# A change to a kernel

A Trainium2 kernel in raw Bass. Each change is traced through the code before it is run; then its result is given, and at the end why.

## The inputs

From the reference program:

~~~python
kernel_name = 'mk_audio_tower_d2_tok_audfeat512_r4_db443b'
~~~

The reference program's inputs, by name, type and shape:

~~~text
x: float32 [8, 4096, 128]
L0_tok_W: float32 [1, 128]
L0_tok_b: float32 [1]
L0_attn_ln_w: float32 [128]
L0_attn_Wc: float32 [128, 64]
L0_attn_Wqkv: float32 [64, 384]
L0_attn_Wreso: float32 [64, 16]
L0_attn_qn_w: float32 [32]
L0_attn_kn_w: float32 [32]
L0_attn_Wg: float32 [64, 128]
L0_attn_head_decay: float32 [4]
L0_attn_temperature: float32 [1]
L0_attn_Wp: float32 [128, 128]
L0_attn_mem_w: float32 [128]
L0_ffn_Wr: float32 [128, 8]
L0_ffn_br: float32 [8]
L0_ffn_W1: float32 [8, 128, 512]
L0_ffn_b1: float32 [8, 512]
L0_ffn_W2: float32 [8, 512, 128]
L0_ffn_b2: float32 [8, 128]
L1_attn_video_embeds: float32 [128, 64, 128]
L1_attn_Wq: float32 [128, 128]
L1_attn_bq: float32 [128]
L1_attn_Wk: float32 [128, 128]
L1_attn_bk: float32 [128]
L1_attn_Wv: float32 [128, 128]
L1_attn_bv: float32 [128]
L1_attn_Wo: float32 [128, 128]
L1_attn_bo: float32 [128]
L1_ffn_router_w: float32 [128, 8]
L1_ffn_w1: float32 [8, 128, 512]
L1_ffn_b1: float32 [8, 512]
L1_ffn_w2: float32 [8, 512, 128]
L1_ffn_b2: float32 [8, 128]
L1_ffn_gamma: float32 [8, 128]
L1_ffn_beta: float32 [8, 128]
~~~

## The kernel

This version passes the check below. Parts that the changes do not touch are left out, as marked.

~~~python
from contextlib import ExitStack
import numpy as np
import concourse.bass as bass
from concourse import mybir
F32 = mybir.dt.float32
F32R = mybir.dt.float32r
BF16 = mybir.dt.bfloat16
I32 = mybir.dt.int32
U32 = mybir.dt.uint32
ALU = mybir.AluOpType
ACT = mybir.ActivationFunctionType
X = mybir.AxisListType.X
ds = bass.ds
P = 128
B, S, D = 8, 4096, 128
BLOCK, TOP = 128, 16
L = S // BLOCK * TOP
N = B * L
G = N // P
TB = L // P
LAT, H0, DH0 = 64, 4, 32
V1 = DH0 + 1
QKV = 3 * D + 4 * H0
E, F = 8, 512
FC = F // P
VID, FR, H1, DH1 = 128, 64, 2, 64
KEYS = VID * FR
KC = 512
# ... lines 29 to 34 stand in the diff
def shape_constants():
    p = np.arange(P)
    block = np.zeros((P, H0, V1))
# ... lines 38 to 45 left out
    cols = {
# ... lines 47 to 52 left out
        "steps": pos + 1.0,
        "blockrow": np.stack([p * BLOCK, (p + P) * BLOCK], 1),
        "descend": row(E - e),
# ... lines 56 to 61 stand in the diff
    for k, v in cols.items():
        at[k] = slice(off, off + v.shape[1])
        off += v.shape[1]
    return at, np.concatenate(list(cols.values()), 1).astype(np.float32)
AT, CONSTANTS = shape_constants()
class Steps:
    def __init__(self, engine, semaphore):
        self.engine, self.semaphore, self.base, self.k = engine, semaphore, 0, 0
    def mark(self, instruction):
        instruction.then_inc(self.semaphore, 1)
# ... lines 72 to 77 stand in the diff
    def turn(self, i, per):
        self.outer, self.per = self.base + self.k, per
        self.base, self.k = self.outer + i * per, 0
    def end(self, turns):
        assert self.k == self.per, (self.k, self.per)
        self.base, self.k = self.outer + turns * self.per, 0
class Kept:
    def __init__(self, nc, ctx, has):
        def sb(n, s, d=F32):
            return ctx.enter_context(nc.sbuf_tensor(n, s, d))
        self.consts = sb("consts", [P, CONSTANTS.shape[1]])
        self.hidden = sb("hidden", [P, G, D])
        self.keys = sb("keys", [P, H1 * KEYS], F32R)
        self.values = sb("values", [P, H1, KEYS // P, DH1])
        self.wq2 = sb("wq2", [P, H1, P])
        self.wo2 = sb("wo2", [P, 2, D])
        self.bq2 = sb("bq2", [P, H1])
# ... lines 95 to 102 stand in the diff
    return pool.tensor_tensor(out, square, K.const("minus_half").to_broadcast([P, square.shape[1]]), ALU.pow)
def column(vector):
    return vector.rearrange("(p a) -> p a", a=1)
def everywhere(vector, width):
    return vector.rearrange("(a n) -> a n", a=1).to_broadcast([P, width])
def allocators(nc, ctx, phase):
    return (lambda n, s, d=F32: ctx.enter_context(nc.sbuf_tensor(f"{phase}_{n}", s, d)),
            lambda n, s, d=F32: ctx.enter_context(nc.psum_tensor(f"{phase}_{n}", s, d)),
            lambda n: ctx.enter_context(nc.semaphore(f"{phase}_{n}")))
def clear_semaphores(nc, first, last):
    with nc.Block() as block:
        @block.gpsimd
# ... lines 115 to 145 stand in the diff
        CT = 8
        TURNS = BLOCK // CT // 4
# ... lines 148 to 155 left out
        rows = sb("rows", [P, 2, TOP], U32)
# ... lines 157 to 164 left out
        psT = ps("psT", [P, 2, KC])
# ... lines 166 to 175 left out
        rows_chosen, rows_out, rows_back = sem("rows_chosen"), sem("rows_out"), sem("rows_back")
# ... lines 177 to 179 left out
        ident = K.const("ident")
        per_token = [P, 2 * CT, D]
        with nc.Block() as block:
# ... lines 183 to 300 left out
            def _(pe):
# ... lines 302 to 307 left out
                with pe.Fori(0, TURNS) as it:
                    for s in range(4):
# ... lines 310 to 325 left out
                        mm.then_inc(values_ready, 1)
        clear_semaphores(nc, consts_in, rows_back)
def zero_dram(sp, K, zeros, done):
    for k, tiles in SLOT_TILES.items():
        view = K.routed_dram[k].rearrange("(n p) d -> p n d", p=P)
        for j in range(0, tiles, E):
            sp.dma_start(view[:, j:j + E, :], zeros[:]).then_inc(done, 16)
def retention(nc, a, K):
    with ExitStack() as ctx:
        sb, _, sem = allocators(nc, ctx, "retention")
# ... lines 336 to 346 left out
        latent_done, qkv_ready, qkv_copied = sem("latent_done"), sem("qkv_ready"), sem("qkv_copied")
        gate_ready, gate_done = sem("gate_ready"), sem("gate_done")
# ... lines 349 to 362 stand in the diff
            latT = sb1("latT", [LAT, L])
            sg = sb1("sg", [P, G, H0, 4])
            dph, amp = sb1("dph", [P, G, H0]), sb1("amp", [P, G, H0])
            rate = sb1("rate", [P, 4, H0])
            cld = sb1("cld", [P, TB, H0])
            half_pi = sb1("half_pi", [P, 1])
            psT = ps1("psT", [P, L])
# ... lines 370 to 372 left out
            zeroed, zeros_set = sem("routed_zeroed"), sem("zeros_set")
            square_ready, root_ready = sem("xn_square_ready"), sem("xn_root_ready")
            weights_ready, act_gates = sem("ret_weights_ready"), sem("act_gates")
            NW = 10
            with nc.Block() as block:
                @block.sync
                def _(sp):
# ... lines 380 to 385 left out
                    sp.dma_start(memw[:], column(a["L0_attn_mem_w"])).then_inc(s_const, 16)
                    sp.dma_start(qkw[:, 0, :], everywhere(a["L0_attn_qn_w"], DH0)).then_inc(s_const, 16)
                    sp.dma_start(qkw[:, 1, :], everywhere(a["L0_attn_kn_w"], DH0)).then_inc(s_const, 16)
                    sp.dma_start(temp[:], everywhere(a["L0_attn_temperature"], 1)).then_inc(s_const, 16)
                    sp.dma_start(hd[:], everywhere(a["L0_attn_head_decay"], H0)).then_inc(s_const, 16)
                    sp.wait_ge(zeros_set, 1)
                    zero_dram(sp, K, zeros, zeroed)
                    sp.wait_ge(zeroed, 16 * sum(SLOT_TILES.values()) // E)
                @block.gpsimd
                def _(pool):
                    pool.memset(zeros[:], 0.0).then_inc(zeros_set, 1)
                    with pool.Fori(0, B) as b:
                        pool.wait_ge(square_ready, b + 1)
                        pool.wait_ge(xn_ready, b)
                        inverse_root(pool, K, sc[:, 1, :], sc[:, 0, :]).then_inc(root_ready, 1)
                @block.vector
                def _(dve):
                    steps = Steps(dve, s_a)
                    dve.wait_ge(s_const, 16 * 11)
                    dve.tensor_scalar(wc[:], wc[:], lnw[:, 0:1], None, ALU.mult).then_inc(weights_ready, 1)
                    dve.tensor_scalar(wp[:], wp[:], memw[:, 0:1], None, ALU.mult).then_inc(weights_ready, 1)
                    with dve.Fori(0, B) as b:
# ... lines 408 to 414 stand in the diff
                        dve.tensor_scalar(sc[:, 0, :], mv[:, :, 1], 1.0 + RMS_EPS, LN_EPS * RMS_EPS, ALU.mult, ALU.add).then_inc(square_ready, 1)
                        dve.wait_ge(root_ready, b + 1)
                        dve.wait_ge(xnT_ready, b)
                        for i in range(TB):
                            ins = dve.tensor_scalar(xn[:, i, :], K.hidden[:, ds(b * TB + i, 1), :].rearrange("p a d -> p (a d)"),
                                                    mv[:, i, 0:1], sc[:, 1, i:i + 1], ALU.subtract, ALU.mult)
                        ins.then_inc(xn_ready, 1)
# ... lines 422 to 443 left out
                    steps.then(dve.tensor_tensor(cld[:], K.const("steps")[:, :, None].to_broadcast([P, TB, H0]),
                                                 rate[:, 0:1, :].to_broadcast([P, TB, H0]), ALU.mult))
# ... lines 446 to 495 left out
        with ExitStack() as inner:
# ... lines 497 to 525 left out
            with nc.Block() as block:
# ... lines 527 to 619 left out
                def _(pe):
# ... lines 621 to 635 left out
                    def back(b, i):
# ... lines 637 to 647 left out
                        pe.transpose(psO[:, 0:P], o[:], ident).then_inc(oT_ready, 1)
# ... lines 649 to 657 left out
def route_and_mix(nc, a, K, top, out=None):
    last = top == 2
# ... lines 660 to 663 left out
    tiles = SLOT_TILES[top]
    phase = f"moe{top}"
    with ExitStack() as ctx:
        sb, ps, sem = allocators(nc, ctx, phase)
        ident = K.const("ident")
# ... lines 669 to 671 left out
        b2 = sb("b2", [P, E, D])
        slots = sb("slots", [P, top, G], U32)
        share = sb("share", [P, 2, G])
        owner = sb("owner", [1, tiles], I32)
        if last:
            gamma, beta = sb("gamma", [P, E, D]), sb("beta", [P, E, D])
        weights_in, bias_set = sem("weights_in"), sem("bias_set")
        weights_landed = 16 * ((3 if last else 2) + 3 + FC)
# ... lines 680 to 686 stand in the diff
            logits = sbr("logits", [P, G, E])
            picked = [sbr(f"picked{k}", [P, G, E]) for k in range(top)]
            work, equal = sbr("work", [P, G, E]), sbr("equal", [P, G, E])
# ... lines 690 to 693 left out
            count, first, end = sbr("count", [P, E]), sbr("first", [P, E]), sbr("end", [P, E])
            pairs = sbr("pairs", [P, E, E])
            place = sbr("place", [P, G])
# ... lines 697 to 709 stand in the diff
                    sp.dma_start(router[:], a[names["router"]]).then_inc(weights_in, 16)
                    if last:
                        sp.dma_start(gamma[:].rearrange("p e d -> p (e d)"), everywhere(a["L1_ffn_gamma"].rearrange("e d -> (e d)"), E * D)).then_inc(weights_in, 16)
                        sp.dma_start(beta[:].rearrange("p e d -> p (e d)"), everywhere(a["L1_ffn_beta"].rearrange("e d -> (e d)"), E * D)).then_inc(weights_in, 16)
                    else:
                        sp.dma_start(router_bias[:], everywhere(a["L0_ffn_br"], E)).then_inc(weights_in, 16)
                    sp.dma_start(w1[:], a[names["w1"]].rearrange("e d f -> d e f")).then_inc(weights_in, 16)
                    sp.dma_start(w2[:], a[names["w2"]].rearrange("e (c p) d -> p e c d", p=P)).then_inc(weights_in, 16)
                    sp.dma_start(b2[:].rearrange("p e d -> p (e d)"), everywhere(a[names["b2"]].rearrange("e d -> (e d)"), E * D)).then_inc(weights_in, 16)
                    for c in range(FC):
                        sp.dma_start(b1[:, c, :], a[names["b1"]][:, c * P:(c + 1) * P].rearrange("e p -> p e"),
# ... lines 721 to 742 stand in the diff
                    pool.wait_ge(routed, 16 * top * G)
# ... lines 744 to 762 stand in the diff
                        pe.matmul(psC[:, (g + 1) * E:G * E].rearrange("p (g e) -> p g e", e=E), all_ones[:],
                                  picks[:, g:g + 1, :].to_broadcast([P, G - 1 - g, E]), start=False, stop=(g == G - 2), skip_group_check=True)
                    for g in range(G):
                        mm = pe.matmul(psN[:, 0:E], all_ones[:], picks[:, g, :], start=(g == 0), stop=(g == G - 1))
                    mm.then_inc(ranks_ready, 1)
                @block.vector
                def _(dve):
                    if last:
# ... lines 771 to 791 stand in the diff
                    for k in range(top):
                        steps.then(dve.tensor_reduce(peak[:, k, :], scores[:], X, ALU.max))
# ... lines 794 to 800 left out
                    if last:
                        dve.tensor_tensor(share[:, 0, :], peak[:, 1, :], peak[:, 0, :], ALU.subtract).then_inc(peaks_apart, 1)
                    steps.mark(dve.tensor_copy(before[:], K.const("before")))
                    steps.mark(dve.memset(all_ones[:], 1.0))
                    steps.wait()
                    if last:
                        dve.tensor_tensor(picks[:], picked[0][:], picked[1][:], ALU.add).then_inc(picks_ready, 1)
                        dve.wait_ge(gates_exped, 1)
# ... lines 809 to 811 left out
                    else:
                        dve.tensor_copy(picks[:], picked[0][:]).then_inc(picks_ready, 1)
                    dve.wait_ge(ranks_ready, 1)
# ... lines 815 to 817 left out
                    steps.then(dve.tensor_tensor(pairs[:], count[:, None, :].to_broadcast([P, E, E]),
                                                 K.const("earlier").rearrange("p (e f) -> p e f", e=E), ALU.mult))
                    steps.then(dve.tensor_reduce(first[:], pairs[:], X, ALU.add))
                    steps.then(dve.tensor_tensor(end[:], first[:], count[:], ALU.add))
# ... lines 822 to 827 stand in the diff
                        dve.tensor_copy(slots[:, k, :], place[:]).then_inc(slots_ready, 1)
                        dve.wait_ge(slots_ready, k + 1)
                    steps.then(dve.tensor_tensor(passed[:], K.const("slot")[0:1, 0:tiles, None].to_broadcast([1, tiles, E]),
                                                 end[0:1, None, :].to_broadcast([1, tiles, E]), ALU.is_ge))
# ... lines 832 to 847 stand in the diff
            result_out = [sem(f"result_out{i}") for i in range(RING // PAIR)]
            rowsT_ready, rowsT_copied = sem("rowsT_ready"), sem("rowsT_copied")
            hid_ready, hid_copied, hidT_ready, hidT_done = sem("hid_ready"), sem("hid_copied"), sem("hidT_ready"), sem("hidT_done")
            mixed_ready, result_ready, mix_steps = sem("mixed_ready"), sem("result_ready"), sem("mix_steps")
            square_ready, root_ready = sem("mix_square_ready"), sem("mix_root_ready")
            turns = tiles // RING
            MARKS = 6 if last else 0
            def slot_rows(ap, t):
                return ap[ds(t * P, PAIR * P), :].rearrange("(n p) d -> p n d", p=P)
            def expert(engine, t):
                return engine.value_load(owner[0:1, ds(t, 1)], min_val=0, max_val=E - 1)
            def experts(engine, first, n):
                return [expert(engine, first + k) for k in range(n)]
            with nc.Block() as block:
                @block.sync
# ... lines 863 to 890 stand in the diff
                        pe.matmul(psH[:, s % 2, :], rowsT[:, s % 2, :], w1[:].rearrange("p e f -> p (e f)")[:, ds(e * F, F)],
# ... lines 892 to 898 stand in the diff
                            mm = pe.transpose(psF[:, s % 2, c * P:(c + 1) * P], hid[:, s % 2, c * P:(c + 1) * P], ident)
                        mm.then_inc(hidT_ready, 1)
                    def second_product(t, s, e, bank_used):
                        pe.wait_ge(hidT_done, t + 1)
                        if bank_used:
                            pe.wait_ge(result_ready, t - 1)
                        for c in range(FC):
                            mm = pe.matmul(psY[:, s % 2, 0:D], hidT[:, s % 2, c * P:(c + 1) * P],
                                           w2[:].rearrange("p e c d -> p (e c d)")[:, ds(e * (FC * D) + c * D, D)],
                                           start=(c == 0), stop=(c == FC - 1))
                        mm.then_inc(mixed_ready, 1)
                    def turn(first, it, opening, closing):
                        begin = 0 if opening else -2
# ... lines 912 to 935 left out
                def _(act):
                    def rows_copy(t, s):
                        act.wait_ge(rowsT_ready, t + 1)
                        act.activation(rowsT[:, s % 2, :], psX[:, 0:P], ACT.Copy).then_inc(rowsT_copied, 1)
                    def activate(t, s, e):
# ... lines 941 to 945 left out
                        ins.then_inc(hidT_done, 1)
# ... lines 947 to 962 left out
                def _(dve):
                    steps = Steps(dve, mix_steps)
                    def hidden_copy(t, s):
                        dve.wait_ge(hid_ready, t + 1)
# ... lines 967 to 1044 stand in the diff
        ident = K.const("ident")
        qT = sb("normT", [P, (B + 1) * L])
        mixed = sb("mixed", [P, G, D])
        norm_ready, normT_ready, normT_copied = sem("norm_ready"), sem("normT_ready"), sem("normT_copied")
        with ExitStack() as inner:
            sbn, psn, _ = allocators(nc, inner, "crossnorm")
            norm = LayerNorm(nc, inner, "crossnorm")
            psT = psn("psT", [P, 2, L])
            tail_set = sem("tail_set")
            with nc.Block() as block:
# ... lines 1055 to 1081 stand in the diff
                            act.wait_ge(normT_ready, b + 1)
                            act.activation(qT[:, ds(b * L, L)], psT[:, s, :], ACT.Copy).then_inc(normT_copied, 1)
        with ExitStack() as inner:
# ... lines 1085 to 1092 left out
            psL, psT = psa("psL", [P, TB, KC]), psa("psT", [P, 2, KC])
# ... lines 1094 to 1096 left out
            logits_ready, maxima_ready, shifted, exped = sem("logits_ready"), sem("maxima_ready"), sem("shifted"), sem("exped")
# ... lines 1098 to 1126 left out
                    def step(u, s, head, key, earlier):
                        pe.wait_ge(normalised, u + 1)
                        for k in range(SUB):
                            mm = pe.transpose(psT[:, s % 2, k * P:(k + 1) * P], weights[:, s, k * P:(k + 1) * P], ident)
                        mm.then_inc(transposed, 1)
                        logits(head, s, key)
                        pe.wait_ge(maxima_ready, u + 4)
                        shift((s + 3) % TB)
                        if earlier:
                            pe.wait_ge(copied, u)
                            mix(*earlier)
# ... lines 1138 to 1183 left out
                    def step(u, s):
                        maximum(s, u + 4)
                        reciprocal((s + 2) % TB, u + 2)
                        total((s + 3) % TB, u + 3)
# ... lines 1188 to 1217 left out
                    def step(u, s):
                        copy(s, u)
                        exponential((s + 3) % TB, u + 3)
# ... lines 1221 to 1236 left out
                def _(pool):
                    with pool.Fori(0, B * H1 * NKC) as n:
                        for s in range(TB):
                            pool.wait_ge(scales_ready, n * TB + s + 1)
                            w = videos(weights[:, s, :])
                            pool.tensor_tensor(w, w, scales[:, s, :, None].to_broadcast([P, VC, FR]), ALU.mult).then_inc(normalised, 1)
# ... lines 1243 to 1252 left out
                def _(pool):
                    with pool.Fori(0, B // 2) as it:
                        for s in range(2):
                            b = it * 2 + s
                            pool.wait_ge(mixedT_ready, it * 2)
                            pool.tensor_copy(stage[:, s], mixed[:, ds(b * TB, TB), :]).then_inc(staged, 1)
                            rows = K.hidden[:, ds(b * TB, TB), :]
                            pool.tensor_tensor(rows, rows, K.bo_all[:, None, :].to_broadcast([P, TB, D]), ALU.add).then_inc(bias_added, 1)
# ... lines 1261 to 1279 left out
                def _(act):
                    with act.Fori(0, B // 2) as it:
                        for s in range(2):
                            act.wait_ge(mixedT_ready, it * 2 + s + 1)
                            act.activation(mixedT[:, s], psT[:, s, :].rearrange("p (r side) -> p side r", side=2), ACT.Copy).then_inc(mixedT_copied, 1)
                @block.vector
                def _(dve):
                    with dve.Fori(0, B // 2) as it:
                        for s in range(2):
                            b = it * 2 + s
                            dve.wait_ge(bias_added, b + 1)
                            dve.wait_ge(out_ready, b + 1)
                            rows = K.hidden[:, ds(b * TB, TB), :].rearrange("p (h m) d -> p h (m d)", h=H1)
                            dve.tensor_tensor(rows, rows, psY[:, s, :, 0:TB // H1 * D], ALU.add).then_inc(out_added, 1)
def audio_tower(nc, a, out, phases=9):
    with ExitStack() as ctx:
        K = Kept(nc, ctx, a)
# ... lines 1297 to 1309 left out
                def _(sp):
                    sp.dma_start(out.rearrange("b (i p) d -> p (b i) d", p=P), K.hidden[:]).then_inc(done, 16)
                    sp.wait_ge(done, 16)
# ... lines 1313 to 1328 left out
~~~

## The check

Each version is built for the chip and then run in the instruction-level simulator with its race detector on. The run must end, and the outputs must be finite and agree with the reference within bounds. A version can fail by a data race, a semaphore race, a deadlock, NaN or inf, wrong values, a read of memory that it has not written, or a refusal by the build. The simulator fills memory that was never written with NaN and refuses most reads of bytes that still belong to an earlier tile.

## Change 1, to the kernel above

~~~diff
--- before.py
+++ after.py
@@ -29,6 +29,7 @@
 VC = KC // FR
 NKC = KEYS // KC
 SUB = KC // P
+RW = D + 2
 SLOT_TILES = {1: G + E, 2: 2 * G + E}
 LN_EPS, RMS_EPS = 1e-5, 1e-6
 BIG = 1e30
@@ -56,6 +57,7 @@
         "tiles128": row(np.arange(G) * P),
         "earlier": row((e[None, :] < e[:, None]) * 1.0),
         "minus_half": np.full((P, 1), -0.5),
+        "token": np.arange(G)[None, :] * P + p[:, None],
         "slot": row(np.arange(SLOT_TILES[2])),
     }
     at, off = {}, 0
@@ -72,6 +74,9 @@
         self.k += 1
     def wait(self):
         self.engine.wait_ge(self.semaphore, self.base + self.k)
+    def wait_apart(self, mark):
+        self.wait()
+        self.engine.memset(mark, 0.0)
     def then(self, instruction):
         self.mark(instruction)
         self.wait()
@@ -95,8 +100,8 @@
         self.bo_all = sb("bo_all", [P, D])
         self.neg_ident = sb("neg_ident", [P, P], F32R)
         self.rows_dram = nc.dram_tensor("chosen_rows", [N], U32).ap()
-        self.routed_dram = {k: nc.dram_tensor(f"routed{k}", [t * P, D], F32).ap() for k, t in SLOT_TILES.items()}
-        self.result_dram = {k: nc.dram_tensor(f"result{k}", [t * P, D], F32).ap() for k, t in SLOT_TILES.items()}
+        self.routed_dram = {k: nc.dram_tensor(f"routed{k}", [t * P, RW], F32).ap() for k, t in SLOT_TILES.items()}
+        self.result_dram = {k: nc.dram_tensor(f"result{k}", [1 + k * N, D], F32).ap() for k in SLOT_TILES}
     def const(self, name):
         return self.consts[:, AT[name]]
 def inverse_root(pool, K, out, square):
@@ -115,31 +120,33 @@
         def _(pool):
             pool.sem_clear(range(first.num, last.num + 1))
 class LayerNorm:
-    def __init__(self, nc, ctx, phase):
+    def __init__(self, nc, ctx, phase, scale=1.0, eps=LN_EPS):
         sb, _, sem = allocators(nc, ctx, phase)
-        self.rows = sb("rows", [P, TB, D])
-        self.stats, self.mv = sb("stats", [P, TB, 6]), sb("mv", [P, TB, 2])
-        self.square, self.root = sb("square", [P, TB]), sb("root", [P, TB])
+        self.scale, self.eps = scale, eps
+        self.rows = sb("rows", [P, 2, TB, D])
+        self.stats, self.mv = sb("stats", [P, G, 6]), sb("mv", [P, G, 2])
+        self.square, self.root = sb("square", [P, G]), sb("root", [P, G])
         self.steps, self.square_ready, self.root_ready = sem("norm_steps"), sem("square_ready"), sem("root_ready")
-        self.marks = 2 * TB
-    def on_vector(self, dve, steps, b, hidden, used, ready):
+    def statistics(self, dve, hidden):
+        with dve.Fori(0, B) as b:
+            for i in range(TB):
+                dve.bn_stats(self.stats[:, ds(b * TB + i, 1), :].rearrange("p a d -> p (a d)"),
+                             hidden[:, ds(b * TB + i, 1), :].rearrange("p a d -> p (a d)")).then_inc(self.steps, 1)
+        dve.wait_ge(self.steps, G)
+        for g in range(G):
+            dve.bn_aggr(self.mv[:, g, :], self.stats[:, g, :]).then_inc(self.steps, 1)
+        dve.wait_ge(self.steps, 2 * G)
+        dve.tensor_scalar(self.square[:], self.mv[:, :, 1], self.scale, self.eps, ALU.mult, ALU.add).then_inc(self.square_ready, 1)
+    def roots(self, pool, K):
+        pool.wait_ge(self.square_ready, 1)
+        inverse_root(pool, K, self.root[:], self.square[:]).then_inc(self.root_ready, 1)
+    def batch(self, dve, b, s, hidden, used, ready):
+        dve.wait_ge(used, b + 1)
         for i in range(TB):
-            steps.mark(dve.bn_stats(self.stats[:, i, :], hidden[:, ds(b * TB + i, 1), :].rearrange("p a d -> p (a d)")))
-        steps.wait()
-        for i in range(TB):
-            steps.mark(dve.bn_aggr(self.mv[:, i, :], self.stats[:, i, :]))
-        steps.wait()
-        dve.tensor_scalar(self.square[:], self.mv[:, :, 1], LN_EPS, None, ALU.add).then_inc(self.square_ready, 1)
-        dve.wait_ge(self.root_ready, b + 1)
-        dve.wait_ge(used, b)
-        for i in range(TB):
-            ins = dve.tensor_scalar(self.rows[:, i, :], hidden[:, ds(b * TB + i, 1), :].rearrange("p a d -> p (a d)"),
-                                    self.mv[:, i, 0:1], self.root[:, i:i + 1], ALU.subtract, ALU.mult)
+            g = ds(b * TB + i, 1)
+            ins = dve.tensor_scalar(self.rows[:, s, i, :], hidden[:, g, :].rearrange("p a d -> p (a d)"),
+                                    self.mv[:, g, 0], self.root[:, g], ALU.subtract, ALU.mult)
         ins.then_inc(ready, 1)
-    def on_pool(self, pool, K, b, ready):
-        pool.wait_ge(self.square_ready, b + 1)
-        pool.wait_ge(ready, b)
-        inverse_root(pool, K, self.root[:], self.square[:]).then_inc(self.root_ready, 1)
 def select_and_project(nc, a, K):
     with ExitStack() as ctx:
         sb, ps, sem = allocators(nc, ctx, "select")
@@ -349,14 +356,14 @@
         ident = K.const("ident")
         with ExitStack() as inner:
             sb1, ps1, _ = allocators(nc, inner, "project")
-            zeros = sb1("zeros", [P, E, D])
+            zeros = sb1("zeros", [P, E, RW])
             wc = sb1("wc", [P, LAT])
             wall = sb1("wall", [LAT, QKV + D])
             lnw, memw = sb1("lnw", [P, 1]), sb1("memw", [P, 1])
             qkw = sb1("qkw", [P, 2, DH0])
             temp, hd = sb1("temp", [P, 1]), sb1("hd", [P, H0])
             stats = sb1("stats", [P, TB, 6])
-            mv = sb1("mv", [P, TB, 2])
+            mv, pause = sb1("mv", [P, TB, 2]), sb1("pause", [P, 1])
             sc = sb1("sc", [P, 4, TB])
             xn = sb1("xn", [P, TB, D])
             xnT = sb1("xnT", [P, L])
@@ -408,7 +415,7 @@
                         steps.turn(b, 2 * TB)
                         for i in range(TB):
                             steps.mark(dve.bn_stats(stats[:, i, :], K.hidden[:, ds(b * TB + i, 1), :].rearrange("p a d -> p (a d)")))
-                        steps.wait()
+                        steps.wait_apart(pause[:])
                         for i in range(TB):
                             steps.mark(dve.bn_aggr(mv[:, i, :], stats[:, i, :]))
                         steps.wait()
@@ -680,7 +687,7 @@
         with ExitStack() as inner:
             sbr, psr, _ = allocators(nc, inner, phase + "route")
             norm = LayerNorm(nc, inner, phase + "norm")
-            normed = sbr("normed", [P, G, D])
+            normed = sbr("normed", [P, G, RW])
             router = sbr("router", [P, E])
             router_bias = sbr("router_bias", [P, E])
             normT = sbr("normT", [P, 2, L])
@@ -697,13 +704,13 @@
             passed = sbr("passed", [1, tiles, E])
             tile_expert = sbr("tile_expert", [1, tiles])
             psT = psr("psT", [P, 2, L])
-            psR = psr("psR", [P, 2, 512])
+            psR = psr("psR", [P, 512])
             psC, psN = psr("psC", [P, 512]), psr("psN", [P, 512])
             peaks_apart = sem("peaks_apart")
             norm_ready, normT_ready, normT_copied, rows_kept = sem("norm_ready"), sem("normT_ready"), sem("normT_copied"), sem("rows_kept")
-            logits_ready, logits_done, route_steps = sem("logits_ready"), sem("logits_done"), sem("route_steps")
-            picks_ready, ranks_ready, gates_exped, slots_ready, routed = (sem(n) for n in (
-                "picks_ready", "ranks_ready", "gates_exped", "slots_ready", "routed"))
+            logits_ready, route_steps = sem("logits_ready"), sem("route_steps")
+            picks_ready, ranks_ready, gates_exped, slots_ready, tagged, routed = (sem(n) for n in (
+                "picks_ready", "ranks_ready", "gates_exped", "slots_ready", "tagged", "routed"))
             with nc.Block() as block:
                 @block.sync
                 def _(sp):
@@ -721,22 +728,24 @@
                                      allow_slow_non_contiguous=True).then_inc(weights_in, 16)
                 @block.scalar
                 def _(act):
+                    act.nop().then_inc(rows_kept, 2)
                     with act.Fori(0, B // 2) as it:
                         for s in range(2):
                             b = it * 2 + s
                             act.wait_ge(normT_ready, b + 1)
+                            act.wait_ge(logits_ready, b + 1)
                             act.activation(normT[:, s, :], psT[:, s, :], ACT.Copy).then_inc(normT_copied, 1)
-                            act.activation(normed[:, ds(b * TB, TB), :], norm.rows[:], ACT.Copy).then_inc(rows_kept, 1)
+                            act.activation(normed[:, ds(b * TB, TB), 0:D], norm.rows[:, s], ACT.Copy).then_inc(rows_kept, 1)
                     if last:
                         act.wait_ge(peaks_apart, 1)
                         act.activation(share[:, 1, :], share[:, 0, :], ACT.Exp).then_inc(gates_exped, 1)
                 @block.gpsimd
                 def _(pool):
-                    with pool.Fori(0, B) as b:
-                        norm.on_pool(pool, K, b, norm_ready)
-                    pool.wait_ge(slots_ready, top)
-                    pool.wait_ge(rows_kept, B)
+                    norm.roots(pool, K)
+                    pool.wait_ge(rows_kept, B + 2)
                     for k in range(top):
+                        pool.wait_ge(slots_ready, k + 1)
+                        pool.wait_ge(tagged, 2 * (k + 1))
                         for g in range(G):
                             pool.indirect_dma_start(K.routed_dram[top], bass.IndirectOffsetOnAxis(ap=slots[:, k, g:g + 1], axis=0),
                                                     normed[:, g, :], None).then_inc(routed, 16)
@@ -744,19 +753,27 @@
                 @block.tensor
                 def _(pe):
                     pe.wait_ge(weights_in, weights_landed)
-                    with pe.Fori(0, B // 2) as it:
+                    pe.nop().then_inc(logits_ready, 2)
+                    def turn_rows(b, s):
+                        pe.wait_ge(norm_ready, b + 1)
+                        pe.wait_ge(rows_kept, b + 1)
+                        for i in range(TB):
+                            mm = pe.transpose(psT[:, s, i * P:(i + 1) * P], norm.rows[:, s, i, :], ident)
+                        mm.then_inc(normT_ready, 1)
+                    def rate(b, s):
+                        pe.wait_ge(normT_copied, b + 1)
+                        for i in range(TB):
+                            mm = pe.matmul(psR[:, ds(b * (TB * E) + i * E, E)], normT[:, s, i * P:(i + 1) * P], router[:], start=True, stop=True,
+                                           skip_group_check=True)
+                        mm.then_inc(logits_ready, 1)
+                    turn_rows(0, 0)
+                    turn_rows(1, 1)
+                    rate(0, 0)
+                    with pe.Fori(1, B // 2) as it:
                         for s in range(2):
-                            b = it * 2 + s
-                            pe.wait_ge(norm_ready, b + 1)
-                            for i in range(TB):
-                                mm = pe.transpose(psT[:, s, i * P:(i + 1) * P], norm.rows[:, i, :], ident)
-                            mm.then_inc(normT_ready, 1)
-                            pe.wait_ge(normT_copied, b + 1)
-                            pe.wait_ge(logits_done, it * 2)
-                            for i in range(TB):
-                                mm = pe.matmul(psR[:, s, i * E:(i + 1) * E], normT[:, s, i * P:(i + 1) * P], router[:], start=True, stop=True,
-                                               skip_group_check=True)
-                            mm.then_inc(logits_ready, 1)
+                            turn_rows(it * 2 + s, s)
+                            rate(it * 2 + s - 1, 1 - s)
+                    rate(B - 1, 1)
                     pe.wait_ge(picks_ready, 1)
                     pe.matmul(psC[:, 0:G * E], before[:], picks[:].rearrange("p g e -> p (g e)"), start=True, stop=False, skip_group_check=True)
                     for g in range(G - 1):
@@ -771,21 +788,15 @@
                         dve.memset(router_bias[:], 0.0).then_inc(bias_set, 1)
                         dve.wait_ge(bias_set, 1)
                     dve.wait_ge(weights_in, weights_landed)
-                    steps = Steps(dve, norm.steps)
-                    def collect(b, s):
-                        dve.wait_ge(logits_ready, b + 1)
-                        dve.tensor_tensor(logits[:, ds(b * TB, TB), :], psR[:, s, 0:TB * E].rearrange("p (i e) -> p i e", e=E),
-                                          router_bias[:, None, :].to_broadcast([P, TB, E]), ALU.add).then_inc(logits_done, 1)
+                    norm.statistics(dve, K.hidden)
+                    dve.wait_ge(norm.root_ready, 1)
                     with dve.Fori(0, B // 2) as it:
-                        steps.turn(it, 2 * norm.marks)
                         for s in range(2):
-                            b = it * 2 + s
-                            dve.wait_ge(rows_kept, b)
-                            norm.on_vector(dve, steps, b, K.hidden, normT_ready, norm_ready)
-                            collect(b, s)
-                    steps.end(B // 2)
-                    dve.wait_ge(logits_done, B)
+                            norm.batch(dve, it * 2 + s, s, K.hidden, rows_kept, norm_ready)
                     steps = Steps(dve, route_steps)
+                    dve.wait_ge(logits_ready, B + 2)
+                    steps.then(dve.tensor_tensor(logits[:], psR[:, 0:G * E].rearrange("p (g e) -> p g e", e=E),
+                                                 router_bias[:, None, :].to_broadcast([P, G, E]), ALU.add))
                     def per_tile(ap):
                         return ap[:, :, None].to_broadcast([P, G, E])
                     scores = logits
@@ -822,6 +833,13 @@
                     steps.then(dve.tensor_scalar(first[:], first[:], float(P), None, ALU.mult))
                     steps.then(dve.tensor_tensor(work[:], psC[:, 0:G * E].rearrange("p (g e) -> p g e", e=E),
                                                  first[:, None, :].to_broadcast([P, G, E]), ALU.add))
+                    def tag(k):
+                        dve.tensor_scalar(normed[:, :, D].bitcast(U32), K.const("token"), float(1 + k * N), None, ALU.add).then_inc(tagged, 1)
+                        if last:
+                            dve.tensor_copy(normed[:, :, D + 1], share[:, k, :]).then_inc(tagged, 1)
+                        else:
+                            dve.memset(normed[:, :, D + 1], 1.0).then_inc(tagged, 1)
+                    tag(0)
                     for k in range(top):
                         steps.then(dve.tensor_tensor(equal[:], picked[k][:], work[:], ALU.mult))
                         steps.then(dve.tensor_reduce(place[:], equal[:], X, ALU.add))
@@ -832,16 +850,19 @@
                     steps.then(dve.tensor_reduce(tile_expert[:], passed[:], X, ALU.add))
                     steps.then(dve.tensor_scalar(tile_expert[:], tile_expert[:], float(E - 1), None, ALU.min))
                     steps.then(dve.tensor_copy(owner[:], tile_expert[:]))
+                    for k in range(1, top):
+                        dve.wait_ge(routed, 16 * G * k)
+                        tag(k)
         with ExitStack() as inner:
             sbe, pse, _ = allocators(nc, inner, phase + "mix")
             RING, PAIR = 8, 2
-            rows = sbe("rows", [P, RING, D])
+            rows = sbe("rows", [P, RING, RW])
             rowsT = sbe("rowsT", [P, 2, P])
             hid = sbe("hid", [P, 2, F])
             hidT = sbe("hidT", [P, 2, F])
             result = sbe("result", [P, RING, D])
-            stats, mv = sbe("stats", [P, 6]), sbe("mv", [P, 2])
-            square, root = sbe("square", [P, 1]), sbe("root", [P, 1])
+            stats, mv = sbe("stats", [P, 6]), sbe("mv", [P, 2, 2])
+            square, root, pause = sbe("square", [P, 2]), sbe("root", [P, 2]), sbe("pause", [P, 1])
             psX = pse("psX", [P, 512])
             psH, psF, psY = pse("psH", [P, 2, F]), pse("psF", [P, 2, F]), pse("psY", [P, 2, 512])
             rows_in = [sem(f"rows_in{i}") for i in range(RING // PAIR)]
@@ -863,28 +884,39 @@
                 def _(sp):
                     def load(t, s):
                         sp.dma_start(rows[:, s:s + PAIR, :], slot_rows(K.routed_dram[top], t)).then_inc(rows_in[s // PAIR], 16)
-                    read = result_ready if last else rowsT_ready
                     for s in range(0, RING, PAIR):
                         load(s, s)
                     with sp.Fori(1, turns) as it:
                         for s in range(0, RING, PAIR):
-                            sp.wait_ge(read, (it - 1) * RING + s + PAIR)
+                            sp.wait_ge(result_out[s // PAIR], it * (16 * PAIR))
                             load(it * RING + s, s)
                 @block.gpsimd
                 def _(pool):
-                    with pool.Fori(0, turns) as it:
+                    def send(t, s):
+                        pool.wait_ge(result_ready, t + 1)
+                        pool.indirect_dma_start(K.result_dram[top], bass.IndirectOffsetOnAxis(ap=rows[:, s, D:D + 1].bitcast(U32), axis=0),
+                                                result[:, s, :], None).then_inc(result_out[s // PAIR], 16)
+                    def step(t, s, behind):
+                        if last:
+                            pool.wait_ge(square_ready, t + 1)
+                            if behind:
+                                pool.wait_ge(result_ready, t - 1)
+                            inverse_root(pool, K, root[:, s % 2:s % 2 + 1], square[:, s % 2:s % 2 + 1]).then_inc(root_ready, 1)
+                            if behind:
+                                send(t - 1, (s - 1) % RING)
+                        else:
+                            send(t, s)
+                    for s in range(RING):
+                        step(s, s, s >= 2)
+                        if last and s == 1:
+                            send(0, 0)
+                    with pool.Fori(1, turns) as it:
                         for s in range(RING):
-                            t = it * RING + s
-                            if last:
-                                pool.wait_ge(square_ready, t + 1)
-                                pool.wait_ge(result_ready, t)
-                                inverse_root(pool, K, root[:], square[:]).then_inc(root_ready, 1)
-                            if s % PAIR == PAIR - 1:
-                                s0 = s - PAIR + 1
-                                pool.wait_ge(result_ready, t + 1)
-                                pool.dma_start(slot_rows(K.result_dram[top], it * RING + s0), result[:, s0:s0 + PAIR, :]).then_inc(result_out[s // PAIR], 16)
+                            step(it * RING + s, s, True)
+                    if last:
+                        send(tiles - 1, RING - 1)
                     for n in range(RING // PAIR):
-                        pool.wait_ge(result_out[n], 16 * turns)
+                        pool.wait_ge(result_out[n], 16 * PAIR * turns)
                 @block.tensor
                 def _(pe):
                     def first_product(t, s, e):
@@ -892,7 +924,7 @@
                                   start=True, stop=True).then_inc(hid_ready, 1)
                     def turn_rows(s, turn):
                         pe.wait_ge(rows_in[s // PAIR], (turn + 1) * 16)
-                        pe.transpose(psX[:, 0:P], rows[:, s, :], ident).then_inc(rowsT_ready, 1)
+                        pe.transpose(psX[:, 0:P], rows[:, s, 0:D], ident).then_inc(rowsT_ready, 1)
                     def turn_hidden(t, s):
                         pe.wait_ge(hid_copied, t + 1)
                         for c in range(FC):
@@ -967,78 +999,81 @@
                         dve.tensor_copy(hid[:, s % 2, :], psH[:, s % 2, :]).then_inc(hid_copied, 1)
                     def of_expert(table, e):
                         return table[:].rearrange("p e d -> p (e d)")[:, ds(e * D, D)]
-                    def finish(t, s, it, e):
-                        dve.wait_ge(result_out[s // PAIR], it * 16)
+                    def begin(t, s, it, e):
                         res, mixed = result[:, s, :], psY[:, s % 2, 0:D]
                         if not last:
                             dve.wait_ge(mixed_ready, t + 1)
                             dve.tensor_tensor(res, mixed, of_expert(b2, e), ALU.add).then_inc(result_ready, 1)
                             return
-                        steps.then(dve.tensor_tensor(res, rows[:, s, :], of_expert(b2, e), ALU.add))
+                        dve.wait_ge(rows_in[s // PAIR], 16 * it + 16)
+                        steps.then(dve.tensor_tensor(res, rows[:, s, 0:D], of_expert(b2, e), ALU.add))
                         dve.wait_ge(mixed_ready, t + 1)
                         steps.then(dve.tensor_tensor(res, mixed, res, ALU.add))
-                        steps.then(dve.bn_stats(stats[:], res))
-                        steps.then(dve.bn_aggr(mv[:], stats[:]))
-                        dve.tensor_scalar(square[:], mv[:, 1:2], RMS_EPS, None, ALU.add).then_inc(square_ready, 1)
+                        steps.mark(dve.bn_stats(stats[:], res))
+                        steps.wait_apart(pause[:])
+                        steps.then(dve.bn_aggr(mv[:, s % 2, :], stats[:]))
+                        dve.tensor_scalar(square[:, s % 2:s % 2 + 1], mv[:, s % 2, 1:2], RMS_EPS, None, ALU.add).then_inc(square_ready, 1)
+                    def finish(t, s, e):
+                        if not last:
+                            return
+                        res = result[:, s, :]
+                        steps.then(dve.scalar_tensor_tensor(res, res, mv[:, s % 2, 0:1], of_expert(gamma, e), ALU.subtract, ALU.mult))
                         dve.wait_ge(root_ready, t + 1)
-                        steps.then(dve.tensor_scalar(res, res, mv[:, 0:1], root[:], ALU.subtract, ALU.mult))
-                        steps.then(dve.tensor_tensor(res, res, of_expert(gamma, e), ALU.mult))
-                        dve.tensor_tensor(res, res, of_expert(beta, e), ALU.add).then_inc(result_ready, 1)
+                        steps.then(dve.scalar_tensor_tensor(res, res, root[:, s % 2:s % 2 + 1], of_expert(beta, e), ALU.mult, ALU.add))
+                        dve.tensor_scalar(res, res, rows[:, s, D + 1:D + 2], None, ALU.mult).then_inc(result_ready, 1)
                     dve.wait_ge(weights_in, weights_landed)
                     e = experts(dve, 0, RING - 2)
                     hidden_copy(0, 0)
                     hidden_copy(1, 1)
                     for s in range(2, RING):
                         hidden_copy(s, s)
-                        finish(s - 2, s - 2, 0, e[s - 2])
+                        begin(s - 2, s - 2, 0, e[s - 2])
+                        if s > 2:
+                            finish(s - 3, s - 3, e[s - 3])
                     with dve.Fori(1, turns) as it:
                         steps.turn(it - 1, RING * MARKS)
-                        e = experts(dve, it * RING - 2, RING)
+                        e = experts(dve, it * RING - 3, RING + 1)
                         for s in range(RING):
                             t = it * RING + s
                             hidden_copy(t, s)
-                            finish(t - 2, (s - 2) % RING, it - 1 if s < 2 else it, e[s])
+                            begin(t - 2, (s - 2) % RING, it - 1 if s < 2 else it, e[s + 1])
+                            finish(t - 3, (s - 3) % RING, e[s])
                     steps.end(turns - 1)
-                    e = experts(dve, tiles - 2, 2)
-                    finish(tiles - 2, RING - 2, turns - 1, e[0])
-                    finish(tiles - 1, RING - 1, turns - 1, e[1])
+                    e = experts(dve, tiles - 3, 3)
+                    begin(tiles - 2, RING - 2, turns - 1, e[1])
+                    finish(tiles - 3, RING - 3, e[0])
+                    begin(tiles - 1, RING - 1, turns - 1, e[2])
+                    finish(tiles - 2, RING - 2, e[1])
+                    finish(tiles - 1, RING - 1, e[2])
         with ExitStack() as inner:
             sbb, _, _ = allocators(nc, inner, phase + "back")
             back = sbb("back", [P, top, G, D])
-            taken = [[sem(f"taken{k}_{q}") for q in range(2)] for k in range(top)]
-            added, stored = sem("added"), sem("stored")
-            QT = G // 2
+            back_in, added, stored = [sem(f"back_in{q}") for q in range(4)], sem("added"), sem("stored")
+            QT = G // 4
             with nc.Block() as block:
-                @block.gpsimd
-                def _(pool):
-                    for g in range(G):
+                @block.sync
+                def _(sp):
+                    for q in range(4):
+                        part = slice(q * QT, (q + 1) * QT)
                         for k in range(top):
-                            pool.indirect_dma_start(back[:, k, g, :], None, K.result_dram[top],
-                                                    bass.IndirectOffsetOnAxis(ap=slots[:, k, g:g + 1], axis=0)).then_inc(taken[k][g // QT], 16)
+                            tokens = K.result_dram[top][1 + k * N:1 + (k + 1) * N, :].rearrange("(g p) d -> p g d", p=P)
+                            sp.dma_start(back[:, k, part, :], tokens[:, part, :]).then_inc(back_in[q], 16)
+                    if last:
+                        rows_out = out.rearrange("b (i p) d -> p (b i) d", p=P)
+                        for q in range(4):
+                            part = slice(q * QT, (q + 1) * QT)
+                            sp.wait_ge(added, top * (q + 1))
+                            sp.dma_start(rows_out[:, part, :], K.hidden[:, part, :]).then_inc(stored, 16)
+                        sp.wait_ge(stored, 64)
                 @block.vector
                 def _(dve):
-                    steps = 0
-                    for q in range(2):
-                        half = slice(q * QT, (q + 1) * QT)
-                        rows = K.hidden[:, half, :]
+                    for q in range(4):
+                        part = slice(q * QT, (q + 1) * QT)
+                        dve.wait_ge(back_in[q], 16 * top)
                         for k in range(top):
-                            dve.wait_ge(taken[k][q], 16 * QT)
-                            part = back[:, k, half, :]
-                            if last:
-                                dve.tensor_tensor(part, part, share[:, k, half, None].to_broadcast([P, QT, D]), ALU.mult).then_inc(added, 1)
-                                steps += 1
-                                dve.wait_ge(added, steps)
-                            dve.tensor_tensor(rows, rows, part, ALU.add).then_inc(added, 1)
-                            steps += 1
-                            dve.wait_ge(added, steps)
-                if last:
-                    @block.sync
-                    def _(sp):
-                        rows_out = out.rearrange("b (i p) d -> p (b i) d", p=P)
-                        for q in range(2):
-                            sp.wait_ge(added, 4 * (q + 1))
-                            sp.dma_start(rows_out[:, q * QT:(q + 1) * QT, :], K.hidden[:, q * QT:(q + 1) * QT, :]).then_inc(stored, 16)
-                        sp.wait_ge(stored, 32)
+                            rows = K.hidden[:, part, :]
+                            dve.tensor_tensor(rows, rows, back[:, k, part, :], ALU.add).then_inc(added, 1)
+                            dve.wait_ge(added, q * top + k + 1)
 def cross_attention(nc, a, K):
     with ExitStack() as ctx:
         sb, ps, sem = allocators(nc, ctx, "cross")
@@ -1055,27 +1090,27 @@
                 @block.vector
                 def _(dve):
                     dve.memset(qT[:, B * L:(B + 1) * L], 0.0).then_inc(tail_set, 1)
-                    steps = Steps(dve, norm.steps)
-                    with dve.Fori(0, B) as b:
-                        steps.turn(b, norm.marks)
-                        norm.on_vector(dve, steps, b, K.hidden, normT_ready, norm_ready)
-                    steps.end(B)
+                    norm.statistics(dve, K.hidden)
+                    dve.wait_ge(norm.root_ready, 1)
+                    with dve.Fori(0, B // 2) as it:
+                        for s in range(2):
+                            norm.batch(dve, it * 2 + s, s, K.hidden, normT_copied, norm_ready)
                 @block.gpsimd
                 def _(pool):
-                    with pool.Fori(0, B) as b:
-                        norm.on_pool(pool, K, b, norm_ready)
+                    norm.roots(pool, K)
                 @block.tensor
                 def _(pe):
                     with pe.Fori(0, B // 2) as it:
                         for s in range(2):
                             b = it * 2 + s
                             pe.wait_ge(norm_ready, b + 1)
-                            pe.wait_ge(normT_copied, it * 2)
+                            pe.wait_ge(normT_copied, b + 1)
                             for i in range(TB):
-                                mm = pe.transpose(psT[:, s, i * P:(i + 1) * P], norm.rows[:, i, :], ident)
+                                mm = pe.transpose(psT[:, s, i * P:(i + 1) * P], norm.rows[:, s, i, :], ident)
                             mm.then_inc(normT_ready, 1)
                 @block.scalar
                 def _(act):
+                    act.nop().then_inc(normT_copied, 2)
                     with act.Fori(0, B // 2) as it:
                         for s in range(2):
                             b = it * 2 + s
~~~

### Trace

1. Hunks in order.
- `RW = D + 2` = 130, new const `token` [P,32], and `wait_apart` (a wait, then a memset of a pause cell).
- `routed{k}` rows widen to 130. `result{k}` becomes [1+k*4096, 128].
- LayerNorm gets `rows` [P,2,4,128], stats for all 32 tiles, and one root for the whole phase.
- Retention: `zeros` gets width 130, and `pause` is added.
- Route: `normed` [P,32,130], `psR` one bank, `logits_done` dropped, `tagged` added, and the PE loop is skewed by one batch.
- Mix: `rows` width 130, `mv`, `square` and `root` doubled, scatter by tag, DVE split into `begin`/`finish`.
- Back: plain loads with `back_in[4]`, quarters instead of halves.
- Cross: norm ring of two.

2. Constants: L=512, N=4096, G=32, TB=4, and tiles are 40 or 72, so turns are 5 or 9. `zero_dram` views routed rows as [p,n,130] and writes [P,8,130], so shapes agree. Every routed byte is written before the mix load, tag columns included.

3. `LayerNorm.statistics`: 32 `bn_stats` increments, wait 32, 32 `bn_aggr`, wait 64, then `square`. Pool waits `square_ready` 1 and DVE waits `root_ready` 1. Every read-after-write has a wait. The scalars `mv[:, g, 0]` and `root[:, g]` are [P,1] at a register offset. A [P,1] pointer operand is legal on this engine. The Trainium skill does not say whether its offset may come from a register, so the builder question stays open.

4. Route semaphores. `act.nop().then_inc(rows_kept, 2)` gives 2 at the start, and ACT batch b raises it to b+3. DVE batch 0 waits 1, batch 1 waits 2, batch 2 waits 3. The value 3 follows ACT's copy of `rows[:,0]`, which itself waited on `normT_ready` 1, so both readers of that slot are done. Batch 7 waits 8, meaning batch 5 is kept. Could a nop increment fire early and mislead? It stands for no work, so an early firing is harmless.

5. PE order is T0, T1, R0, then it=1: T2, R1, T3, R2, and it=3: T6, R5, T7, R6, then R7.
- `turn_rows(2,0)` waits `rows_kept` 3: ACT read `psT[:,0]` of batch 0 before that increment.
- ACT batch 2 waits `logits_ready` 3 = nop 2 + R0, so `normT[:,0]` is free.
- R0 waits `normT_copied` 1, which ACT gives once T0 is done.

No cycle exists. DVE waits `B + 2` = 10 = 2+8 before reading the psR bank, so no PE write is left to collide with it. The 256 columns fit one bank, and each matmul is its own group on its own columns.

6. Tags. `tag(0)` writes column 128 as U32 (token+1) and column 129. ACT writes only `0:D`, so bytes are disjoint. Token plus 1+4096 is at most 8192, exact in fp32. Pool waits `rows_kept` 10, `slots_ready` k+1 and `tagged` 2(k+1). For top=2, DVE waits `routed` 512 before `tag(1)`. Pool cannot start k=1 until `tagged` is 4, so 512 can only come from all 32 DMAs of k=0. `share` feeds the tag after `ranks_ready` and several `steps.then` waits; lines 809 to 811 are not printed.

7. Mix loads. `load(it*8+s)` waits `result_out[s//2] >= 32*it`. Two sends of 16 per turn share each semaphore, but the wait takes the full total, and turn `it` sends need the load first. So the mark proves both earlier scatters landed, along with their reads of `rows` and `result`. The removed `result_out` wait in `finish` is replaced: for last, `rows_in` 16*it+16 precedes writing `res`. For top=1, `mixed_ready` follows PE's `rows_in` wait, which follows that load.

8. Steps count: begin has tt, tt, bn_stats, bn_aggr = 4, and finish has 2, so MARKS=6. Before the loop there are 6 begins and 5 finishes. A loop turn has 8 of each = 48 = 8*6. At it=1, s=0: begin(6) uses `e[1]` = expert of 6, finish(5) uses `e[0]` = expert of 5. Tail: begin 70, finish 69, begin 71, finish 70, finish 71 for 72 tiles. Indices agree. The unmarked `pause` memset is followed by a marked and waited DVE instruction before its next write, and DVE is strict FIFO.

9. Pool in top=2: step(t) waits `square_ready` t+1 and `result_ready` t-1, so root slot t%2 is free after finish(t-2). Then send(t-1) waits `result_ready` t. DVE order is begin(t), finish(t-1), and finish(t-1) needs root_ready t, given by pool step(t-1). First trips: root0, root1, send0, then root2, send1. Last: root71, send70, send71. `square[:,t%2]` is overwritten in begin(t) after finish(t-2) waited on its root. This closes.

10. Does PE deadlock? `second_product(t)` waits `result_ready` t-1, i.e. finish(t-2), which DVE issues after hidden_copy(t+1) instead of hidden_copy(t). PE must issue first_product(t+1) before second_product(t). Lines 912 to 935 are not printed, but `begin = 0 if opening else -2` and DVE's own lag of two fit a lag of two, which satisfies it. Load 8 needs send(1), which needs begin(2) and finish(1), well ahead.

11. Arithmetic: (res-mean)*gamma, then *root+beta, then *gate column. Moving the gate before the scatter is the same product. Result rows 1+kN+token come back through `(g p) d` at 1+kN, matching token = g*128+p. Each is written once.

12. Row 0: padding slots have tag 0, so many partitions and many unordered sends write row 0 of `result`. The skill's DMA page says of a repeated index in a scatter that one writer's data stays. Nothing reads row 0, since loads start at row 1, so values are safe. Formally these are unordered DRAM writes to the same bytes. Whether the detector resolves indirect rows is unseen; the passing kernel already has 32 unordered scatters into one tensor, so whole-tensor treatment is not used for them.

13. Back: `back_in[q]` waits 16*top, all DMAs of that quarter. `added` runs 1..4*top, and sp waits top*(q+1) before storing the quarter, then 64. Cross: `normT_copied` starts at 2 and batch b waits b+1, so the two-slot ring matches for `rows` and `psT`. SBUF growth in route is about 3.3 KiB and PSUM shrinks by one bank; the full sum cannot be formed from the printed lines.

14. Weighing: no printed wait fails and counts agree everywhere. The riskiest new access is the scatter by `rows[:, s, D:D+1]`. Its reuse is closed by `sp.wait_ge(result_out[s // PAIR], it * (16 * PAIR))`, and row 0 is never read. What remains is a possible race report on row 0 and builder doubts about the nop increment of 2 and register-offset scalars. The forecast is a pass.

Verdict before the run: it passes the check (chance of passing: 68 in 100).

### Result

The version failed with a data race.

~~~text
RaceCondition: Single-core race (core 0)
WRITE(result1) without proper synchronization with prior op WRITE(result1) that updates moe1_result_out0 to 96, but this WRITE only waited on moe1_result_out0 >= 64. Both are SDMA packets (numbered per (queue, engine) ring, over the whole run, in the order their producers registered them): prior is packets on SWDGE queue 0 (qPoolDynamic) engines 0,1,2,3,4,5,6,7,8,9,10,11,12,13,14,15 (#81 on engine 0); current is packets on SWDGE queue 0 (qPoolDynamic) engines 0,1,2,3,4,5,6,7,8,9,10,11,12,13,14,15 (#82 on engine 0): the two DMAs spray these bytes over their engines differently (or the simulator [cut]
Prior Instruction I-2404 :  PL DMACopy out=[dt.float32@result1_set:[[128, 4097], [1, 128]]] in=[dt.float32@moe1mix_result_set+128:[[1024, 128], [1, 128]], dt.uint32@moe1mix_rows_set+258:[[1040, 128], [1, 1]], R[Pool_last_index_2402]] queue=qPoolDynamic mode=Copy oob_is_err=True cce_op=AluOpType.bypass single_packet=False ant_dge_precooked=False  update:S[moe1_result_out0]+=16
Current Instruction I-2410 :  PL DMACopy out=[dt.float32@result1_set:[[128, 4097], [1, 128]]] in=[dt.float32@moe1mix_result_set+256:[[1024, 128], [1, 128]], dt.uint32@moe1mix_rows_set+388:[[1040, 128], [1, 1]], R[Pool_last_index_2408]] queue=qPoolDynamic mode=Copy oob_is_err=True cce_op=AluOpType.bypass single_packet=False ant_dge_precooked=False  update:S[moe1_result_out1]+=16
~~~

## Trying a fix

Step 12 found it: the empty slots of tiles 17 and 18 (`result_out0` 96 prior, `result_out1` current) likely both carry tag 0, so I-2404 and I-2410 write row 0 of `result1` unordered. The message is cut. Each empty slot needs its own spare row, for both `top` values.

~~~diff
--- before.py
+++ after.py
@@ -58,5 +58,5 @@
         "earlier": row((e[None, :] < e[:, None]) * 1.0),
         "minus_half": np.full((P, 1), -0.5),
-        "token": np.arange(G)[None, :] * P + p[:, None],
+        "token": np.arange(SLOT_TILES[2])[None, :] * P + p[:, None],
         "slot": row(np.arange(SLOT_TILES[2])),
     }
@@ -102,5 +102,5 @@
         self.rows_dram = nc.dram_tensor("chosen_rows", [N], U32).ap()
         self.routed_dram = {k: nc.dram_tensor(f"routed{k}", [t * P, RW], F32).ap() for k, t in SLOT_TILES.items()}
-        self.result_dram = {k: nc.dram_tensor(f"result{k}", [1 + k * N, D], F32).ap() for k in SLOT_TILES}
+        self.result_dram = {k: nc.dram_tensor(f"result{k}", [1 + 2 * N + t * P, D], F32).ap() for k, t in SLOT_TILES.items()}
     def const(self, name):
         return self.consts[:, AT[name]]
@@ -358,4 +358,5 @@
             sb1, ps1, _ = allocators(nc, inner, "project")
             zeros = sb1("zeros", [P, E, RW])
+            spare = sb1("spare", [P, SLOT_TILES[2], 2])
             wc = sb1("wc", [P, LAT])
             wall = sb1("wall", [LAT, QKV + D])
@@ -396,7 +397,11 @@
                     sp.dma_start(temp[:], everywhere(a["L0_attn_temperature"], 1)).then_inc(s_const, 16)
                     sp.dma_start(hd[:], everywhere(a["L0_attn_head_decay"], H0)).then_inc(s_const, 16)
-                    sp.wait_ge(zeros_set, 1)
+                    sp.wait_ge(zeros_set, 3)
                     zero_dram(sp, K, zeros, zeroed)
                     sp.wait_ge(zeroed, 16 * sum(SLOT_TILES.values()) // E)
+                    for k, t in SLOT_TILES.items():
+                        view = K.routed_dram[k].rearrange("(n p) d -> p n d", p=P)
+                        sp.dma_start(view[:, :, D:D + 2], spare[:, 0:t, :]).then_inc(zeroed, 16)
+                    sp.wait_ge(zeroed, 16 * sum(SLOT_TILES.values()) // E + 16 * len(SLOT_TILES))
                 @block.gpsimd
                 def _(pool):
@@ -409,4 +414,6 @@
                 def _(dve):
                     steps = Steps(dve, s_a)
+                    dve.tensor_scalar(spare[:, :, 0].bitcast(U32), K.const("token"), float(1 + 2 * N), None, ALU.add).then_inc(zeros_set, 1)
+                    dve.memset(spare[:, :, 1], 0.0).then_inc(zeros_set, 1)
                     dve.wait_ge(s_const, 16 * 11)
                     dve.tensor_scalar(wc[:], wc[:], lnw[:, 0:1], None, ALU.mult).then_inc(weights_ready, 1)
@@ -835,5 +842,5 @@
                                                  first[:, None, :].to_broadcast([P, G, E]), ALU.add))
                     def tag(k):
-                        dve.tensor_scalar(normed[:, :, D].bitcast(U32), K.const("token"), float(1 + k * N), None, ALU.add).then_inc(tagged, 1)
+                        dve.tensor_scalar(normed[:, :, D].bitcast(U32), K.const("token")[:, 0:G], float(1 + k * N), None, ALU.add).then_inc(tagged, 1)
                         if last:
                             dve.tensor_copy(normed[:, :, D + 1], share[:, k, :]).then_inc(tagged, 1)
~~~

Empty slots now point at rows from 8193 up, one per slot, while tokens keep rows 1 to 8192, so no two sends share a row. The largest tag is 17408, the last row of `result2`. The tag DMAs follow the full wait on the zero fill. New risks are 736 more bytes per partition in the projection phase, the build of the narrow DMA, and a fault in the `top` 2 phase that the first stop hid. A pass is likelier than not. Chance of passing: 75 in 100.

The patched version passed the check.

The pass confirms that a row of its own for every empty slot removes the race, and that the narrow tag DMAs build and the `top` 2 phase holds; the patched version was not run on a chip. The patch cures the fault for the check and takes back nothing of the change. It costs two DMAs and one more wait after the zero fill, larger `result1` and `result2`, and wider constants in every phase. No hunk was tested alone.

## Why change 1 failed

The message faults two DMA writes to the same DRAM bytes with no wait that orders them. By the code nothing reads row 0, so the check fails such writes even where nothing reads the bytes.

Before the change, `slot_rows` stores gave each pair of tiles its own rows of `result`, so empty slots never met.

A chip should give the same output, since the loads start at row 1. What the DMA page says of a repeated row is about one DMA, not two.

On a chip. Only the checker objects to this; by the code and the pages no harm to the result on a chip follows (not run).

The trace in hindsight. Step 12 found the exact place: "many partitions and many unordered sends write row 0". It then closed it with "Nothing reads row 0", which settles the values but not the race: the check fails a version for a data race whatever its values.

Its second ground was turned the wrong way. The passing kernel's 32 unordered scatters into `routed` go to distinct slots. That they pass suggests that indirect rows are resolved individually, which is what lets a shared row 0 be caught.

Two printed facts were enough: the zeroed tag column, and consecutive sends of different pairs that use different `result_out` semaphores with no wait on the preceding one.

Step 14 then carried row 0 only as "a possible race report" and ranked a pass above it. The semaphore and step counts in steps 4 to 9 hold, and the patched version passed with them unchanged.

To carry over. When a change turns plain stores into a scatter by stored index, check where the padding rows point: a shared dump row hit by sends that no wait orders is a write-write race to this checker, even if it is never read.
